# A change to a kernel

A Trainium2 kernel in Tile for eight cores. Each change is traced through the code before it is run; then its result is given, and at the end why.

## The reference

~~~python
import numpy as np
import jax
import jax.numpy as jnp
def _softmax(x, axis=-1):
    return jax.nn.softmax(x, axis=axis)
def _gelu(x):
    return jax.nn.gelu(x, approximate=True)
def _silu(x):
    return jax.nn.silu(x)
def _sigmoid(x):
    return jax.nn.sigmoid(x)
def _layernorm(x, axis=-1, eps=1e-05):
    m = jnp.mean(x, axis=axis, keepdims=True)
    v = jnp.var(x, axis=axis, keepdims=True)
    return (x - m) / jnp.sqrt(v + eps)
def _scatter_add(tgt, idx, src, axis=0):
    return tgt.at[idx].add(src)
def _segment_sum(src, seg, n):
    return jax.ops.segment_sum(src, seg, n)
kernel_name = 'mk_seq_postln_d1_jaxref_r8_d1ba2f'
def setup_float32(seed: int=0):
    np.random.seed(seed)
    _w = jnp.asarray
    def _L0_attn_setup():
        import jax, jax.numpy as jnp
        import numpy as np
        HIDDEN = 512
        NUM_HEADS = 32
        HEAD_DIM = HIDDEN // NUM_HEADS
        def _fp8_roundtrip(x):
            return x.astype(jnp.float8_e4m3fn).astype(jnp.float32)
        key = jax.random.key(0)
        ks = jax.random.split(key, 10)
        B, S = (2, 512)
        hidden_states = jax.random.normal(ks[0], (B, S, HIDDEN), dtype=jnp.float32)
        scale = 0.02
        def lin(kw, kb):
            w = jax.random.normal(kw, (HIDDEN, HIDDEN), dtype=jnp.float32) * scale
            b = jax.random.normal(kb, (HIDDEN,), dtype=jnp.float32) * scale
            return (w, b)
        wq, bq = lin(ks[1], ks[2])
        wk, bk = lin(ks[3], ks[4])
        wv, bv = lin(ks[5], ks[6])
        wl, bl = lin(ks[7], ks[8])
        wq, bq = (_fp8_roundtrip(wq), _fp8_roundtrip(bq))
        wk, bk = (_fp8_roundtrip(wk), _fp8_roundtrip(bk))
        wv, bv = (_fp8_roundtrip(wv), _fp8_roundtrip(bv))
        return {'hidden_states': hidden_states, 'wq': wq, 'bq': bq, 'wk': wk, 'bk': bk, 'wv': wv, 'bv': bv, 'wl': wl, 'bl': bl}
    _L0_attn_in = _L0_attn_setup()
    def _L0_ffn_setup():
        import jax, jax.numpy as jnp
        import numpy as np
        import math
        B, S, IN, OUT = (4, 256, 512, 512)
        E, R, K = (8, 64, 128)
        SCALE = 64.0 / 64.0
        MULTIPLIER = 1.0
        key = jax.random.key(0)
        ks = jax.random.split(key, 6)
        return {'x': jax.random.normal(ks[0], (B, S, IN), jnp.float32), 'W_org': jax.random.normal(ks[1], (OUT, IN), jnp.float32) * 0.02, 'lora_down': jax.random.normal(ks[2], (E, IN, R), jnp.float32) * 0.02, 'lora_up': jax.random.normal(ks[3], (E, R, OUT), jnp.float32) * 0.02, 'lora_keys': jax.random.normal(ks[4], (E, K), jnp.float32), 'Wq': jax.random.normal(ks[5], (K, IN), jnp.float32) * 0.02}
    _L0_ffn_in = _L0_ffn_setup()
    _d = {'L0_attn_hidden_states': _L0_attn_in['hidden_states'], 'L0_attn_wq': _L0_attn_in['wq'], 'L0_attn_bq': _L0_attn_in['bq'], 'L0_attn_wk': _L0_attn_in['wk'], 'L0_attn_bk': _L0_attn_in['bk'], 'L0_attn_wv': _L0_attn_in['wv'], 'L0_attn_bv': _L0_attn_in['bv'], 'L0_attn_wl': _L0_attn_in['wl'], 'L0_attn_bl': _L0_attn_in['bl'], 'L0_ffn_W_org': _L0_ffn_in['W_org'], 'L0_ffn_lora_down': _L0_ffn_in['lora_down'], 'L0_ffn_lora_up': _L0_ffn_in['lora_up'], 'L0_ffn_lora_keys': _L0_ffn_in['lora_keys'], 'L0_ffn_Wq': _L0_ffn_in['Wq']}
    _x0 = _d['L0_attn_hidden_states']
    _d['L0_attn_hidden_states'] = jax.random.normal(jax.random.fold_in(jax.random.key(0), 1), (4, 256, 512), dtype=_x0.dtype)
    del _x0
    return _d
def reference_float32(L0_attn_hidden_states, L0_attn_wq, L0_attn_bq, L0_attn_wk, L0_attn_bk, L0_attn_wv, L0_attn_bv, L0_attn_wl, L0_attn_bl, L0_ffn_W_org, L0_ffn_lora_down, L0_ffn_lora_up, L0_ffn_lora_keys, L0_ffn_Wq):
    def _L0_attn_ref(hidden_states, wq, bq, wk, bk, wv, bv, wl, bl):
        import jax, jax.numpy as jnp
        import numpy as np
        HIDDEN = 512
        NUM_HEADS = 32
        HEAD_DIM = HIDDEN // NUM_HEADS
        def _fp8_roundtrip(x):
            return x.astype(jnp.float8_e4m3fn).astype(jnp.float32)
        B, S, E = hidden_states.shape
        H, D = (NUM_HEADS, HEAD_DIM)
        q = (hidden_states @ wq.T + bq).reshape(B, S, H, D)
        k = (hidden_states @ wk.T + bk).reshape(B, S, H, D)
        v = (hidden_states @ wv.T + bv).reshape(B, S, H, D)
        latent = hidden_states @ wl.T + bl
        scores = jnp.einsum('bshd,bstd->bsht', q, k) / np.sqrt(D).astype(np.float32)
        probs = jax.nn.softmax(scores, axis=-1)
        context = jnp.einsum('bsht,bstd->bshd', probs, v).reshape(B, S, E)
        return context
    def _L0_ffn_ref(x, W_org, lora_down, lora_up, lora_keys, Wq):
        import jax, jax.numpy as jnp
        import numpy as np
        import math
        B, S, IN, OUT = (4, 256, 512, 512)
        E, R, K = (8, 64, 128)
        SCALE = 64.0 / 64.0
        MULTIPLIER = 1.0
        base = jnp.einsum('bsi,oi->bso', x, W_org)
        q = jnp.einsum('bi,ki->bk', x.mean(axis=1), Wq)
        scores = jnp.einsum('bk,ek->be', q, lora_keys) / math.sqrt(K)
        coeffs = jax.nn.softmax(scores, axis=-1)
        h = jnp.einsum('bsi,eir->bser', x, lora_down)
        delta = jnp.einsum('be,bser,ero->bso', coeffs, h, lora_up)
        return base + delta * (SCALE * MULTIPLIER)
    x = L0_attn_hidden_states
    x = _layernorm(x + _L0_attn_ref(x, L0_attn_wq, L0_attn_bq, L0_attn_wk, L0_attn_bk, L0_attn_wv, L0_attn_bv, L0_attn_wl, L0_attn_bl), axis=-1)
    x = _layernorm(x + _L0_ffn_ref(x, L0_ffn_W_org, L0_ffn_lora_down, L0_ffn_lora_up, L0_ffn_lora_keys, L0_ffn_Wq), axis=-1)
    return x
_drawn_inputs = setup_float32
def setup_float32(seed=0):
    import zlib
    import numpy as np
    out = dict(_drawn_inputs(seed))
    spreads = {}
    factors = {'L0_attn_wq': 3.133,
     'L0_attn_bq': 8.0,
     'L0_attn_wk': 2.825,
     'L0_attn_bk': 8.0,
     'L0_attn_bv': 8.0,
     'L0_ffn_lora_keys': 8.0,
     'L0_ffn_Wq': 8.0}
    for name, (base, spread) in spreads.items():
        noise = np.random.default_rng([zlib.crc32(name.encode()), seed]).standard_normal(out[name].shape)
        drawn = base * np.exp(spread * noise) if base else spread * noise
        out[name] = jnp.asarray(drawn.astype(out[name].dtype))
    for name, factor in factors.items():
        out[name] = (out[name] * factor).astype(out[name].dtype)
    return out
def setup_inputs():
    return {k: jnp.asarray(v).astype(jnp.bfloat16) for k, v in setup_float32(0).items()}
def reference(**inputs):
    out = reference_float32(**{k: v.astype(jnp.float32) for k, v in inputs.items()})
    return jax.tree.map(lambda v: v.astype(jnp.bfloat16), out)
~~~

## The kernel

This version passes the check below.

~~~python
from contextlib import ExitStack
from itertools import product
import concourse.bass as bass
import concourse.tile as tile
from concourse import mybir
from concourse.libnrt import get_dma_mask_from_physical, logical_to_physical_core_id
from concourse.masks import make_identity
BF = mybir.dt.bfloat16
F32 = mybir.dt.float32
ACT = mybir.ActivationFunctionType
ALU = mybir.AluOpType
AX = mybir.AxisListType
ET = mybir.EngineType
MESH = ("core_a", "core_b")
EPS = 1e-5
def input_shard_spec():
    return {"L0_attn_hidden_states": (MESH, "hbm", None)}
def _route(arm, rank):
    node = arm.logical - arm.logical % 8 + rank
    phys = logical_to_physical_core_id(node)
    return phys % 8, arm.pa.rid, get_dma_mask_from_physical(arm.pa.phys, phys)
def kernel(tc: tile.TileContext, ins: dict, outs: list) -> None:
    nc = tc.nc
    x_d = ins["L0_attn_hidden_states"][:].flatten_outer_dims()
    w_d = ins["L0_attn_wq"][:].rearrange("(p c) i -> p c i", c=4)
    wo_d = ins["L0_ffn_W_org"][:]
    down_d = ins["L0_ffn_lora_down"][:]
    up_d = ins["L0_ffn_lora_up"][:]
    keys_d = ins["L0_ffn_lora_keys"][:]
    fq_d = ins["L0_ffn_Wq"][:]
    out_d = outs[0][:].flatten_outer_dims()
    with tc.sbuf_pool(name="sb", bufs=1) as sb, tc.psum_pool(name="ps", bufs=1) as psp:
        keep = [psp.tile([128, 512], F32, name="bank%d" % b) for b in range(4)]
        early = tc.psum_pool(name="early", bufs=1)
        pool = early.__enter__()
        bank = [pool.tile([128, 512], F32, name="early%d" % b)[:] for b in range(4)]
        bank += [b[:] for b in keep]
        half = [b.bitcast(BF) for b in bank]
        recv = sb.tile([128, 8], F32, name="recv")
        gath = [sb.tile([128, 512], BF, name="gath%d" % r) for r in range(8)]
        mine = sb.tile([128, 512], BF, name="mine")
        coll = tc.collective(
            replica_groups=[list(range(8))],
            shared_outs=[recv[:]] + [g[:] for g in gath[1:]],
            sems=8,
        )
        order = tc.manual_schedule(engines={ET.PE, ET.Activation, ET.DVE, ET.SP, ET.Pool})
        with order, ExitStack() as stack:
            x = sb.tile([128, 512], BF, name="x")
            w0 = sb.tile([128, 4, 512], BF, name="w0")
            wt = {j: sb.tile([128, 4, 512], BF, name="wt%d" % j) for j in (1, 2)}
            wz = sb.tile([128, 512], BF, name="wz")
            nc.vector.memset(wz[:], 0.0)
            bias = [sb.tile([128, 512], BF, name="bias%d" % j) for j in range(3)]
            for j in range(3):
                nc.vector.memset(bias[j][:], 0.0)
            center = sb.tile([128, 128], BF, name="center")
            nc.vector.memset(center[:], -1.0 / 512.0)
            ident = sb.tile([128, 128], BF, name="ident")
            make_identity(nc, ident[:])
            nc.sync.dma_start(out=x[:], in_=x_d)
            for c in (slice(0, 1), slice(1, 2), slice(2, 4)):
                nc.sync.dma_start(out=w0[:, c], in_=w_d[:, c])
            nc.scalar.preload_act_table_set("natural_log_exp_and_others")
            for j, c in enumerate("qkv"):
                nc.gpsimd.dma_start(out=bias[j][0:1, :], in_=ins["L0_attn_b" + c][:].unsqueeze(0))
            fq = sb.tile([128, 512], BF, name="fq")
            keys = sb.tile([8, 128], BF, name="keys")
            wo = sb.tile([128, 4, 512], BF, name="wo")
            down = sb.tile([128, 8, 4, 64], BF, name="down")
            up = sb.tile([128, 4, 512], BF, name="up")
            for j, c in ((1, "k"), (2, "v")):
                nc.sync.dma_start_transpose(out=wt[j][:], in_=ins["L0_attn_w" + c][:])
            for c in range(4):
                nc.sync.dma_start(out=wo[:, c], in_=wo_d[c * 128 : c * 128 + 128])
            nc.sync.dma_start(out=fq[:], in_=fq_d)
            nc.sync.dma_start(out=keys[:], in_=keys_d)
            for e in (slice(0, 4), slice(4, 8)):
                nc.sync.dma_start(
                    out=down[:, e].rearrange("p e c r -> p e (c r)"),
                    in_=down_d[e].rearrange("e (p c) r -> p e (c r)", c=4),
                )
            for c in (slice(0, 2), slice(2, 4)):
                nc.sync.dma_start(
                    out=up[:, c],
                    in_=up_d.rearrange("e r o -> (e r) o").rearrange("(c p) o -> p c o", p=128)[:, c],
                )
            eps = sb.tile([128, 1], F32, name="eps")
            nc.vector.memset(eps[:], EPS)
            V = sb.tile([128, 32, 17], BF, name="V")
            nc.vector.memset(V[:, :, 16:17], 1.0)
            pmask = sb.tile([128, 2], F32, name="pmask")
            nc.vector.tensor_reduce(
                out=pmask[:],
                in_=ident[:].rearrange("p (a par d) -> p par a d", par=2, d=16),
                axis=AX.XY,
                op=ALU.add,
            )
            def vcopy(out, in_):
                nc.vector.tensor_copy(out=out, in_=in_)
            def acopy(out, in_):
                nc.scalar.copy(out=out, in_=in_)
            def busy(b, n, cols=512):
                for _ in range(n):
                    nc.tensor.matmul(
                        bank[b][:, 0:cols], lhsT=wz[:, 0:128], rhs=wz[:, 0:cols],
                        start=True, stop=True,
                    )
            PS = {(0, 0): 4, (0, 1): 5, (1, 0): 6, (1, 1): 7, (2, 0): 0, (2, 1): 1}
            TB = {(0, 0): 0, (0, 1): 2, (1, 0): 0, (1, 1): 2, (2, 0): 0, (2, 1): 2}
            ps = {
                key: bank[b][:, 0:256].rearrange("p (c n) -> p c n", c=2) for key, b in PS.items()
            }
            def bias_mm(j, hf, start):
                nc.tensor.matmul(
                    ps[j, hf],
                    lhsT=ident[:, 0:1].to_broadcast([128, 128]),
                    rhs=bias[j][:].rearrange("p (q c) -> p c q", c=4)[:, hf * 2 : hf * 2 + 2],
                    start=start,
                    stop=not start,
                )
            busy(7, 32, 64)
            xT = sb.tile([128, 4, 128], BF, name="xT")
            xTj = sb.tile([128, 4, 128], BF, name="xTj")
            hx = [half[b][:, 0:512].rearrange("p (c n) -> p c n", c=4) for b in range(8)]
            for ic in range(4):
                nc.tensor.transpose(
                    hx[4 + ic // 2][:, ic % 2, :], x[:, ic * 128 : (ic + 1) * 128], ident[:]
                )
            vcopy(xT[:, 0:2], hx[4][:, 0:2])
            acopy(xT[:, 2:4], hx[5][:, 0:2])
            for ic in range(4):
                nc.gpsimd.tensor_copy(
                    out=xTj[:, ic].rearrange("p (j tb r) -> p j tb r", j=4, tb=4),
                    in_=xT[:, ic].rearrange("p (tb j r) -> p j tb r", tb=4, j=4),
                )
            wT = {}
            def trans_w(j, hf):
                for g in range(8):
                        k, ic = (g // 4, g % 4) if hf == 0 else (g % 2, g // 2)
                        hb = half[TB[j, hf] + ic // 2].rearrange("p (i k m) -> p i k m", i=4, k=2)
                        nc.tensor.transpose(
                            hb[:, ic % 2, k, :],
                            w0[:, hf * 2 + k, ic * 128 : (ic + 1) * 128],
                            ident[:],
                        )
                wT[j, hf] = sb.tile([128, 4, 2, 128], BF, name="wT%d%d" % (j, hf))
            def evac_w(j, hf, part, eng=None):
                b = TB[j, hf] + part
                (eng or (vcopy, acopy)[part])(
                    wT[j, hf][:, part * 2 : part * 2 + 2].rearrange("p i k m -> p (i k m)"),
                    half[b][:, 0:512],
                )
            hd = [sb.tile([128, 32, 16], BF, name="hd%d" % j) for j in range(2)]
            def proj_mm(j, hf, first=False, last=True, ics=range(4)):
                for ic in ics:
                    nc.tensor.matmul(
                        ps[j, hf],
                        lhsT=(xTj if j == 2 else xT)[:, ic, :],
                        rhs=wT[j, hf][:, ic] if j == 0 else wt[j][:, ic].rearrange(
                            "p (q c) -> p c q", c=4
                        )[:, hf * 2 : hf * 2 + 2],
                        start=first and ic == 0,
                        stop=last and ic == 3,
                    )
            def proj_hd(j, hf):
                if j < 2:
                    out = hd[j][:, :, hf * 8 : hf * 8 + 8].rearrange("p t (c q) -> p c q t", c=2)
                else:
                    out = V[:, :, 0:16].rearrange("p t (q c) -> p c q t", c=4)
                    out = out[:, hf * 2 : hf * 2 + 2]
                high = half[PS[j, hf]][:, 1:512:2]
                nc.vector.transpose(
                    out=out, in_=high.rearrange("p (c h q) -> p c q h", c=2, q=4)
                )
            def dT(j, jj, b, k):
                nc.tensor.transpose(
                    hx[b][:, k, :],
                    hd[j][:, jj * 8 : jj * 8 + 8, :].rearrange("p t d -> p (t d)"),
                    ident[:],
                )
            trans_w(0, 0)
            evac_w(0, 0, 0)
            evac_w(0, 0, 1)
            busy(7, 1, 256)
            busy(7, 1, 64)
            trans_w(0, 1)
            evac_w(0, 1, 0, acopy)
            evac_w(0, 1, 1, vcopy)
            proj_mm(0, 0, first=True, last=False)
            bias_mm(0, 0, False)
            proj_hd(0, 0)
            proj_mm(0, 1, first=True, last=False)
            bias_mm(0, 1, False)
            proj_hd(0, 1)
            bias_mm(1, 0, True)
            proj_mm(1, 0)
            proj_hd(1, 0)
            bias_mm(1, 1, True)
            proj_mm(1, 1)
            proj_hd(1, 1)
            qs = sb.tile([128, 4, 4, 2, 32], BF, name="qs")
            hq = [hx[4 + g][:, 0:2].rearrange("p j (tb h) -> p j tb h", tb=4) for g in range(2)]
            for jj in range(4):
                dT(0, jj, 4 + jj // 2, jj % 2)
            for e in range(2):
                nc.vector.tensor_scalar(
                    out=qs[:, 0:2, :, e], in0=hq[0], scalar1=pmask[:, e : e + 1], scalar2=None,
                    op0=ALU.mult,
                )
                nc.scalar.activation(
                    qs[:, 2:4, :, e], hq[1], ACT.Copy, scale=pmask[:, e : e + 1]
                )
            ks = sb.tile([128, 4, 128], BF, name="ks")
            bias_mm(2, 0, True)
            for jj in range(4):
                dT(1, jj, 6 + jj // 2, jj % 2)
            vcopy(ks[:, 0:2], hx[6][:, 0:2])
            acopy(ks[:, 2:4], hx[7][:, 0:2])
            proj_mm(2, 0)
            proj_hd(2, 0)
            S = [bank[4 + rg] for rg in range(4)]
            for rg2, j, tb, rg1 in product(range(2), range(4), range(4), range(2)):
                rg = rg2 * 2 + rg1
                p, c = tb % 2 * 64, tb // 2 * 128 + j * 32
                nc.tensor.matmul(
                    S[rg][p : p + 64, c : c + 32],
                    lhsT=qs[rg * 32 : rg * 32 + 32, j, tb],
                    rhs=ks[rg * 32 : rg * 32 + 32, j, tb * 32 : tb * 32 + 32],
                    start=j == 0 and tb < 2,
                    stop=False,
                    skip_group_check=True,
                )
            nm = sb.tile([128, 4, 8], BF, name="nm")
            P = [sb.tile([128, 2, 128], BF, name="P%d" % rg) for rg in range(4)]
            PT = sb.tile([128, 4, 2, 128], BF, name="PT")
            def neg_max(rg):
                nc.vector.tensor_reduce(
                    out=nm[:, rg, :],
                    in_=S[rg][:, 0:256].rearrange("p (s t) -> p s t", t=32),
                    axis=AX.X,
                    op=ALU.max,
                    negate=True,
                )
            def sub_max(rg, act=True):
                nc.tensor.matmul(
                    S[rg][:, 0:256],
                    lhsT=ident[:],
                    rhs=nm[:, rg, :].unsqueeze(2).to_broadcast([128, 8, 32]),
                    start=False,
                    stop=True,
                    skip_group_check=True,
                )
                if act:
                    exp_p(rg)
            def exp_p(rg):
                nc.scalar.activation(
                    P[rg][:].rearrange("p b m -> p (b m)"), S[rg][:, 0:256], ACT.Exp, scale=0.25
                )
            def trans_p(rg):
                for e in range(2):
                    nc.tensor.transpose(hx[4 + rg][:, e, :], P[rg][:, e, :], ident[:])
            def context(rg):
                for e in range(2):
                    for tb in range(4):
                        for j in range(4):
                            a = rg * 2 + e
                            nc.tensor.matmul(
                                O[tb * 32 : tb * 32 + 32, j, a * 64 : a * 64 + 17],
                                lhsT=PT[j * 32 : j * 32 + 32, rg, tb // 2].rearrange(
                                    "p (g h) -> p g h", g=4
                                )[:, tb % 2 * 2 + e],
                                rhs=V[j * 32 : j * 32 + 32, tb * 8 + a, :],
                                start=True,
                                stop=True,
                            )
            bias_mm(2, 1, True)
            proj_mm(2, 1, ics=range(2))
            for rg in range(4):
                neg_max(rg)
                sub_max(rg)
                if rg < 2:
                    proj_mm(2, 1, ics=(rg + 2,))
            trans_p(0)
            trans_p(1)
            proj_hd(2, 1)
            early.__exit__(None, None, None)
            mid = tc.psum_pool(name="mid", bufs=1)
            O = mid.__enter__().tile([128, 4, 512], F32, name="O")
            vcopy(PT[:, 0], hx[4][:, 0:2])
            trans_p(2)
            vcopy(PT[:, 1], hx[5][:, 0:2])
            acopy(PT[:, 2], hx[6][:, 0:2])
            trans_p(3)
            vcopy(PT[:, 3], hx[7][:, 0:2])
            for rg in range(4):
                context(rg)
            cc = stack.enter_context(coll)
            sem_x, sem_g = cc.sems[0], cc.sems
            kps = bank[4][:, 256:272]
            for k in range(4):
                nc.tensor.matmul(
                    kps[:, k * 4 : k * 4 + 4],
                    lhsT=keys[:],
                    rhs=ident[0:8, (k // 2 + k) % 2 : 8 : 2],
                    start=True,
                    stop=True,
                )
            keysT = sb.tile([128, 2, 2, 4], BF, name="keysT")
            nc.scalar.activation(
                keysT[:].rearrange("p k m c -> p (k m c)"), kps, ACT.Copy,
                scale=128.0**-0.5 / 256.0,
            )
            xv = x[:].rearrange("p (h d) -> p h d", d=16)
            dh = [slice(0, 8), slice(8, 16)]
            Y = [keep[2 + hf][:, 0:256].rearrange("p (h d) -> p h d", d=8) for hf in range(2)]
            def trans_wo(c, b):
                for oc in range(4):
                    nc.tensor.transpose(hx[b][:, oc, :], wo[:, oc, c::4], ident[:])
            def evac_wo(c, b):
                acopy(woT[:, c], half[b][:, 0:512])
            for hf in range(2):
                nc.tensor.matmul(
                    Y[hf], lhsT=ident[:], rhs=xv[:, :, dh[hf]], start=True, stop=False
                )
            gps = keep[1][:, 320:384].rearrange("p (c e) -> p c e", c=4)
            gT = sb.tile([128, 4, 16], BF, name="gT")
            for c in range(4):
                nc.tensor.matmul(
                    gps[:, c, :],
                    lhsT=fq[:, c::4],
                    rhs=keysT[:].rearrange("p k m c -> p (k m c)"),
                    start=True,
                    stop=True,
                )
            acopy(gT[:], gps)
            woT = sb.tile([128, 4, 512], BF, name="woT")
            for c in range(2):
                trans_wo(c, 4 + c)
                evac_wo(c, 4 + c)
            high = O[:].rearrange("p j (a d) -> p (j a) d", d=64).bitcast(BF)[:, :, 1:34:2]
            raw = sb.tile([128, 17, 32], BF, name="raw")
            rinv = sb.tile([128, 32], BF, name="rinv")
            for ds in (slice(16, 17), slice(0, 8), slice(8, 16)):
                nc.vector.transpose(out=raw[:, ds], in_=high[:, :, ds].rearrange("p a d -> p d a"))
                if ds.start == 0:
                    with nc.allow_low_precision(reason="the context is rounded to bfloat16"):
                        nc.vector.reciprocal(rinv[:], raw[:, 16])
            mid.__exit__(None, None, None)
            ctx = sb.tile([128, 32, 16], BF, name="ctx")
            late = tc.psum_pool(name="late", bufs=1)
            pool = late.__enter__()
            bank = [pool.tile([128, 512], F32, name="late%d" % b)[:] for b in range(4)]
            bank += [b[:] for b in keep]
            half = [b.bitcast(BF) for b in bank]
            hx = [h[:, 0:512].rearrange("p (c n) -> p c n", c=4) for h in half]
            gcp = bank[1][:, 320:384].rearrange("p (c e) -> p c e", c=4)
            gc = sb.tile([128, 4, 16], BF, name="gc")
            st = sb.tile([128, 2, 6], F32, name="sta")
            YT = [bank[2 + q][:, 0:256].rearrange("p (c n) -> p c n", c=2) for q in range(2)]
            for c in range(4):
                nc.tensor.matmul(
                    YT[c // 2][:, c % 2], lhsT=x[:, c::4], rhs=ident[:], start=c % 2 == 0, stop=False,
                    skip_group_check=True,
                )
            for hf in range(2):
                ds = dh[hf]
                nc.vector.tensor_tensor(
                    out=ctx[:, :, ds].rearrange("p h d -> p d h"),
                    in0=raw[:, ds],
                    in1=rinv[:].unsqueeze(1).to_broadcast([128, 8, 32]),
                    op=ALU.mult,
                )
                nc.tensor.matmul(
                    Y[hf], lhsT=ident[:], rhs=ctx[:, :, ds], start=False, stop=True
                )
                if hf == 0:
                    nc.tensor.matmul(gcp, lhsT=ident[:], rhs=gT[:], start=True, stop=False)
                    for c in range(4):
                        nc.tensor.matmul(
                            gcp,
                            lhsT=center[:],
                            rhs=gT[:, c : c + 1, :].to_broadcast([128, 4, 16]),
                            start=False,
                            stop=c == 3,
                        )
                    acopy(gc[:], gcp)
            for c in range(4):
                nc.tensor.matmul(
                    YT[c // 2][:, c % 2], lhsT=ctx[:].rearrange("p h d -> p (h d)")[:, c::4], rhs=ident[:],
                    start=False, stop=True, skip_group_check=True,
                )
            yT = sb.tile([128, 4, 128], BF, name="yT")
            for q in range(2):
                acopy(yT[:, q * 2 : q * 2 + 2], YT[q])
            trans_wo(2, 0)
            trans_wo(3, 1)
            for hf in range(2):
                nc.vector.bn_stats(out=st[:, hf, :], in_=keep[2 + hf][:, 0:256])
            mv = sb.tile([128, 2], F32, name="mva")
            nc.vector.bn_aggr(out=mv[:], in_=st[:])
            lv = sb.tile([128, 2], F32, name="lv")
            r = sb.tile([128, 1], BF, name="r")
            negm = sb.tile([128, 1], BF, name="negm")
            nc.scalar.activation(lv[:, 0:1], mv[:, 1:2], ACT.Ln, bias=eps[:])
            nc.scalar.activation(r[:], lv[:, 0:1], ACT.Exp, scale=-0.5)
            nc.vector.tensor_scalar(
                out=negm[:], in0=mv[:, 0:1], scalar1=-1.0, scalar2=None, op0=ALU.mult
            )
            yg = bank[0][:, 256:272]
            ygs = sb.tile([128, 16], BF, name="ygs")
            sc = bank[1][:, 256:272]
            part = sb.tile([128, 8], F32, name="part")
            def center_y(q):
                nc.tensor.matmul(
                    YT[q],
                    lhsT=negm[:].to_broadcast([128, 128]),
                    rhs=ident[:].unsqueeze(1).to_broadcast([128, 2, 128]),
                    start=False,
                    stop=True,
                    skip_group_check=True,
                )
            center_y(0)
            for c in range(4):
                nc.tensor.matmul(yg, lhsT=yT[:, c], rhs=gc[:, c], start=c == 0, stop=c == 3)
            center_y(1)
            vcopy(ygs[:], yg)
            ycT = sb.tile([128, 4, 128], BF, name="ycT")
            for q in range(2):
                acopy(ycT[:, q * 2 : q * 2 + 2], YT[q])
            nc.tensor.matmul(
                sc, lhsT=r[:].to_broadcast([128, 128]), rhs=ygs[:], start=True, stop=True
            )
            vcopy(part[0:64, :], sc[0:64, 0:8])
            vcopy(part[64:128, :], sc[64:128, 8:16])
            eps2 = sb.tile([128, 1], F32, name="eps2")
            nc.vector.tensor_scalar(
                out=eps2[:], in0=mv[:, 1:2], scalar1=EPS, scalar2=EPS, op0=ALU.add, op1=ALU.mult
            )
            for c in (2, 3):
                for q in range(2):
                    cols = slice(q * 256, q * 256 + 256)
                    vcopy(woT[:, c, cols], half[c - 2][:, cols])
            n_x = None
            for arm in tc.SwitchCoreId([ET.Pool], n=128):
                pid, rid, mask = _route(arm, (arm.logical % 8) ^ 1)
                mask &= -mask
                n_x = bin(mask).count("1")
                cc.remote_dma(
                    recv[:], part[:], remote_sem=sem_x, pid=pid, routing_id=rid, dma_engine_mask=mask
                )
            cc.wait_inc(sem_x, n_x, acquire=[recv[:]])
            tot = sb.tile([128, 8], F32, name="tot")
            gm = sb.tile([128, 1], F32, name="gm")
            nc.vector.tensor_tensor_reduce(
                out=tot[:], in0=part[:], in1=recv[:], scale=-1.0, scalar=3.0e38,
                op0=ALU.add, op1=ALU.min, accum_out=gm[:],
            )
            ge = sb.tile([128, 8], F32, name="ge")
            gs = sb.tile([128, 1], F32, name="gs")
            h = sb.tile([128, 512], BF, name="h")
            for hf, b in enumerate((2, 3)):
                for ic in range(4):
                    nc.tensor.matmul(
                        bank[b][:, 0:256].rearrange("p (e r) -> p e r", e=4),
                        lhsT=ycT[:, ic, :],
                        rhs=down[:, hf * 4 : hf * 4 + 4, ic, :],
                        start=ic == 0,
                        stop=ic == 3,
                    )
                if hf:
                    nc.scalar.activation(
                        ge[:], tot[:], ACT.Exp, bias=gm[:], scale=-1.0, accum_out=gs[:]
                    )
                (acopy, vcopy)[hf](h[:, hf * 256 : hf * 256 + 256], bank[b][:, 0:256])
            hb = [hx[b][:, 0, :] for b in (4, 5, 0, 1)]
            def base_mm(ic, hf):
                nc.tensor.matmul(
                    Y[hf],
                    lhsT=ycT[:, ic, :],
                    rhs=woT[:, ic].rearrange("p (h d) -> p h d", d=16)[:, :, dh[hf]],
                    start=False,
                    stop=False,
                    skip_group_check=True,
                )
            def trans_h(c):
                nc.tensor.transpose(hb[c], h[:, c * 128 : c * 128 + 128], ident[:])
            base_mm(0, 0)
            trans_h(0)
            trans_h(1)
            base_mm(0, 1)
            base_mm(1, 0)
            base_mm(1, 1)
            trans_h(2)
            trans_h(3)
            base_mm(2, 0)
            base_mm(3, 0)
            base_mm(2, 1)
            base_mm(3, 1)
            cf = sb.tile([128, 4], F32, name="cf")
            nc.vector.reciprocal(gs[:], gs[:])
            nc.scalar.activation(cf[:], ge[:, 0:4], ACT.Copy, scale=gs[:])
            hT = [sb.tile([128, 128], BF, name="hT%d" % c) for c in range(4)]
            for c in (0, 2):
                nc.vector.tensor_scalar(
                    out=hT[c][:],
                    in0=hb[c],
                    scalar1=ge[:, c : c + 1],
                    scalar2=gs[:],
                    op0=ALU.mult,
                    op1=ALU.mult,
                )
                nc.scalar.activation(
                    hT[c + 1][:], hb[c + 1], ACT.Copy, scale=cf[:, c + 1 : c + 2]
                )
            st2 = sb.tile([128, 2, 6], F32, name="stb")
            def up_mm(c, hf):
                nc.tensor.matmul(
                    Y[hf],
                    lhsT=hT[c][:],
                    rhs=up[:, c].rearrange("p (h d) -> p h d", d=16)[:, :, dh[hf]],
                    start=False,
                    stop=c == 3,
                    skip_group_check=True,
                )
            for c, hf in ((0, 0), (0, 1), (1, 0), (2, 0), (3, 0), (1, 1), (2, 1), (3, 1)):
                up_mm(c, hf)
            ubf = sb.tile([128, 32, 16], BF, name="ubf")
            for hf in range(2):
                nc.vector.bn_stats(out=st2[:, hf, :], in_=keep[2 + hf][:, 0:256])
            acopy(ubf[:, :, dh[0]], Y[0])
            mv2 = sb.tile([128, 2], F32, name="mvb")
            nc.vector.bn_aggr(out=mv2[:], in_=st2[:])
            r2 = sb.tile([128, 1], F32, name="r2")
            vcopy(ubf[:, :, dh[1]], Y[1])
            nc.scalar.activation(lv[:, 1:2], mv2[:, 1:2], ACT.Ln, bias=eps2[:])
            nc.scalar.activation(r2[:], lv[:, 1:2], ACT.Exp, scale=-0.5)
            nc.vector.tensor_scalar(
                out=mine[:],
                in0=ubf[:].rearrange("p h d -> p (h d)"),
                scalar1=mv2[:, 0:1],
                scalar2=r2[:],
                op0=ALU.subtract,
                op1=ALU.mult,
            )
            for arm in tc.SwitchCoreId([ET.Pool, ET.SP, ET.Activation], n=128):
                rk = arm.logical % 8
                if rk:
                    if rk % 2 == 0:
                        nc.gpsimd.tensor_copy(out=mine[0:1, 0:1], in_=mine[0:1, 0:1])
                    pid, rid, mask = _route(arm, 0)
                    cc.remote_dma(
                        gath[rk][:], mine[:], remote_sem=sem_g[rk], pid=pid, routing_id=rid,
                        dma_engine_mask=mask,
                    )
                else:
                    nc.sync.dma_start(out=out_d[0:128, :], in_=mine[:])
                    for k, s in enumerate((1, 3, 5, 4, 7, 2, 6)):
                        src = logical_to_physical_core_id(arm.logical + s)
                        n = bin(get_dma_mask_from_physical(src, arm.pa.phys)).count("1")
                        cc.wait_inc(sem_g[s], n, acquire=[gath[s][:]])
                        q = nc.scalar if k in (1, 3) else nc.sync
                        q.dma_start(out=out_d[s * 128 : (s + 1) * 128, :], in_=gath[s][:])
            late.__exit__(None, None, None)
~~~

## The check

Each version is built for the chip and then run in the instruction-level simulator with its race detector on. The run must end, and the outputs must be finite and agree with the reference within bounds. A version can fail by a data race, a semaphore race, a deadlock, NaN or inf, wrong values, a read of memory that it has not written, or a refusal by the build. The simulator fills memory that was never written with NaN and refuses most reads of bytes that still belong to an earlier tile. Tile gives a tile its slot at its first write; tiles of one tag take their slots in the order in which the code first writes them, while other ready work may be reordered; a deadlock over slots is found when the kernel is built.

## Change 1, to the kernel above

~~~diff
--- before.py
+++ after.py
@@ -347,6 +347,7 @@
                     with nc.allow_low_precision(reason="the context is rounded to bfloat16"):
                         nc.vector.reciprocal(rinv[:], raw[:, 16])
             mid.__exit__(None, None, None)
+            ctd = sb.tile([128, 16, 32], BF, name="ctd")
             ctx = sb.tile([128, 32, 16], BF, name="ctx")
             late = tc.psum_pool(name="late", bufs=1)
             pool = late.__enter__()
@@ -366,13 +367,13 @@
             for hf in range(2):
                 ds = dh[hf]
                 nc.vector.tensor_tensor(
-                    out=ctx[:, :, ds].rearrange("p h d -> p d h"),
+                    out=ctd[:, ds],
                     in0=raw[:, ds],
                     in1=rinv[:].unsqueeze(1).to_broadcast([128, 8, 32]),
                     op=ALU.mult,
                 )
                 nc.tensor.matmul(
-                    Y[hf], lhsT=ident[:], rhs=ctx[:, :, ds], start=False, stop=True
+                    Y[hf], lhsT=ident[:], rhs=ctd[:, ds].rearrange("p d h -> p h d"), start=False, stop=True
                 )
                 if hf == 0:
                     nc.tensor.matmul(gcp, lhsT=ident[:], rhs=gT[:], start=True, stop=False)
@@ -387,7 +388,7 @@
                     acopy(gc[:], gcp)
             for c in range(4):
                 nc.tensor.matmul(
-                    YT[c // 2][:, c % 2], lhsT=ctx[:].rearrange("p h d -> p (h d)")[:, c::4], rhs=ident[:],
+                    YT[c // 2][:, c % 2], lhsT=ctd[:, c * 4 : c * 4 + 4].rearrange("p d h -> p (d h)"), rhs=ident[:],
                     start=False, stop=True, skip_group_check=True,
                 )
             yT = sb.tile([128, 4, 128], BF, name="yT")
~~~

### Trace

1. The diff, hunk by hunk.
 - Hunk 1 adds an SBUF tile `ctd` [128, 16, 32] bf16, 1024 bytes per partition, own name, pool `sb`. `ctx` stays declared.
 - Hunk 2 redirects the VectorE product from `ctx[:, :, ds]` (viewed d, h) to `ctd[:, ds]`. It also changes the `Y[hf]` matmul's rhs from `ctx[:, :, ds]` to `ctd[:, ds].rearrange("p d h -> p h d")`. The banks are `keep[2]` and `keep[3]`.
 - Hunk 3 changes the stationary operand of the four `YT` matmuls from `ctx` flattened h-major with `[:, c::4]` to `ctd[:, c*4 : c*4+4]` flattened d-major. The banks are late 2 and 3.

2. Space and the unused tile. `ctd` is 1 KiB per partition, a small growth. `ctx` is now never written or read; could the build object? A tile takes its slot at first write, and `gath[0]` is likewise declared and never touched on any path (`shared_outs` uses `gath[1:]`, sends skip rank 0). Nothing here fails.

3. The VectorE write. `out=ctd[:, ds]` is [128, 8, 32], `in0=raw[:, ds]` is [128, 8, 32], and `in1` broadcasts to [128, 8, 32]. The shapes agree. For hf=0, ds=0..7 writes d rows 0 to 7; for hf=1, rows 8 to 15. All 16 rows are written before the `YT` context loop, which follows the hf loop. Operands are bf16 in SBUF starting at partition 0, so they share a quadrant as the Trainium skill's VectorE page advises.

4. The `Y` matmul. The rhs view is p, h (32, step 1), d (8, step 32), so element (h, d) is `ctd[d0+d, h]`, equal to the former `ctx[h, d0+d]`. The out is `Y[hf]`, viewed (h=32, d=8), 256 fp32, within one bank. The x part used `xv[:, :, dh[hf]]` in the same (h, d) order. Does the strided moving operand break anything? Dim 0 remains the partition; later dims are element steps. The values of `Y` are unchanged.

5. Ordering. Tile derives the dependency of each matmul on the `ctd` write from the access; the hf=1 write touches other rows than the hf=0 matmul reads. No new semaphore and no new bank appears. `YT` still opens with `start=c % 2 == 0` on the x matmuls and accumulates with `start=False`, so the has_written state is as before. This closes the race and stale-bit questions.

6. The `YT` stationary operand: which channel sits in column m? With `i = h*16 + d`, the old `[:, c::4]` picks i = 4m + c, hence h = m//4 and d = 4*(m%4) + c. The new slice flattens (d h): m = dd*32 + h, with d = 4c + dd, hence channel h*16 + 4c + dd.

7. By hand, c=0:
 - m=0: old channel 0 (h=0, d=0); new h=0, d=0, channel 0. They agree.
 - m=1: old channel 4 (h=0, d=4); new h=1, d=0, channel 16.
 - m=64: old channel 256 (h=16, d=0); new dd=2, h=0, channel 2.
 - m=127: old channel 508; new dd=3, h=31, channel 499.
 For c=3, m=127: old channel 511; new h=31, d=15, channel 511. m=0: old channel 3; new h=0, d=12, channel 12.

8. Could the other operands follow the new order? The x term in the same bank still uses `lhsT=x[:, c::4]`, channel 4m + c. `gps` uses `fq[:, c::4]`, `trans_wo` uses `wo[:, oc, c::4]`, and `down` is loaded with `"e (p c) r -> p e (c r)"`, c=4, so row 4p + c. All remain at 4m + c. Thus partition m of `YT[c]` holds x of channel 4m + c plus context of a different channel. Both shapes are [128, 128], so nothing refuses it.

9. Size of the error. `yT` feeds the gate scores, and `ycT` feeds `base_mm` and the `down` matmuls. The residual in `Y` and the statistics stay right. Context is a softmax average of values of spread about 0.45 plus a bias, so a few tenths against x of unit spread. Permuting it gives an error of perhaps 0.4 in each entry of y, and through `W_org` (0.02 times sqrt 512, about 0.45) roughly 0.2 on outputs of unit spread. That is far above bfloat16 rounding, and everything stays finite.

10. Forecast. Legality, space, order and initialisation hold. The certain fault on every schedule is the channel permutation of the context in `YT`, giving finite, wrong outputs.

Verdict before the run: it gives wrong values (chance of passing: 3 in 100).

### Result

The version gave wrong values.

~~~text
AssertionError: relative error 1.193602e-01 > 2e-2
assert 0.11936015276895691 < 0.02
~~~

## Trying a fix

Steps 6 to 8 found it: `ctd[:, c * 4 : c * 4 + 4]`, flattened d-major, misorders the context columns against channel 4m + c. The message's relative error 0.119, above 2e-2, fits. The repair must read rows `c::4` with h outer and d inner.

~~~diff
--- before.py
+++ after.py
@@ -389,5 +389,5 @@
             for c in range(4):
                 nc.tensor.matmul(
-                    YT[c // 2][:, c % 2], lhsT=ctd[:, c * 4 : c * 4 + 4].rearrange("p d h -> p (d h)"), rhs=ident[:],
+                    YT[c // 2][:, c % 2], lhsT=ctd[:, c::4].rearrange("p d h -> p h d"), rhs=ident[:],
                     start=False, stop=True, skip_group_check=True,
                 )
~~~

Column m = 4h + k now reads `ctd[4k + c, h]`, channel 16h + 4k + c = 4m + c, matching `x[:, c::4]` and the later operands. The remaining risk is a build refusal of a stationary operand with two free dimensions, steps 1 and 128. `qs[rg * 32 : rg * 32 + 32, j, tb]` already passes two, though contiguous ones. Counts, banks, order and space stay as they were. Chance of passing: 88 in 100.

The patched version was refused by the build.

~~~text
AssertionError: matmul: the stationary operand (lhsT) lowers to [[512, 128], [1, 32], [128, 4]], which must be a [K, M] pattern with exactly one free dimension (got 3 dims including the partition dim); slice or rearrange lhsT so its free dims merge (the compiler back end: "RHS AP can only have one free dimension")
~~~

### A second try, on top of the first

The run shows the column order was the right cause, but the first patch fell short in form. The message says `lhsT` lowers to [[512, 128], [1, 32], [128, 4]], while a stationary operand may have one free dimension. Column 4h + k of `ctd[:, c::4]` lies at offset 32c + 128k + h, so h steps 1 over 32 and k steps 128 over 4, and these never merge. No slice of the d-major tile gives channel 4m + c at one step; `ctx`, h-major, does: offset 4m + c, step 4. A repair can supply that layout while the VectorE product and the `Y` matmuls keep `ctd`. One `acopy` into the still declared `ctx`, before the `YT` loop, supplies it; reordering `x`, `fq`, `wo` and `down` instead would touch far more.

~~~diff
--- before.py
+++ after.py
@@ -387,7 +387,8 @@
                         )
                     acopy(gc[:], gcp)
+            acopy(ctx[:].rearrange("p h d -> p d h"), ctd[:])
             for c in range(4):
                 nc.tensor.matmul(
-                    YT[c // 2][:, c % 2], lhsT=ctd[:, c::4].rearrange("p d h -> p h d"), rhs=ident[:],
+                    YT[c // 2][:, c % 2], lhsT=ctx[:].rearrange("p h d -> p (h d)")[:, c::4], rhs=ident[:],
                     start=False, stop=True, skip_group_check=True,
                 )
~~~

The `lhsT` is the passing kernel's own form, with one free dimension. The copy moves `ctd[d, h]` to `ctx[h, d]` in bfloat16 without rounding, over all 512 elements, after both products in program order. It waits only on VectorE, and the `YT` matmuls wait on it, so no cycle forms. The space grows by 1 KiB for `ctd`. The strided moving operand of `Y` already passed the build; what remains is an unseen further fault. Chance of passing: 96 in 100.

The patched version passed the check.

The pass bears out the channel order, and the patch cures the fault; it was not run on a chip. "The run shows the column order was the right cause" is false: a build refusal tests no values. Nor "must" a repair read rows `c::4` of `ctd`. "It waits only on VectorE" omits `acopy(gc[:], gcp)`, ahead in ScalarE's order and waiting on TensorE. Given up: `YT` reading `ctd` directly, for one added copy.

## Why change 1 failed

The rule, from the code: every term that differs from channel to channel and is summed into one PSUM partition must use the same channel order. Before the change, `ctx` stored as (h, d) and sliced `c::4` gave the order of `x[:, c::4]`. Of the 512 pairs of c and m, only two agree under the change, channels 0 and 511. The arithmetic is fixed by the access patterns, so a chip would produce wrong values as well; not run.

The trace in hindsight. The forecast was right. Steps 6 to 8 decided it, and the sample channels 16, 2, 499, 511 and 12 recount correctly.

Step 9 has two false phrases. "in each entry of y": channels 0 and 511 keep their own context, as step 7's own samples show; step 8's "plus context of a different channel" is false for the same two. "the statistics stay right": true of `st`, taken before `base_mm`, but `st2` reads `keep[2 + hf]` after the wrong terms were added.

Its "roughly 0.2" was an estimate. The failing run reached the comparison of values, so the legality and ordering doubts of steps 2 to 5 brought no failure. The patched version keeps the `ctd` product and the permuted rhs of `Y`, and it passed.

To carry over. When a tile is re-laid out so that a strided slice becomes contiguous, compute the channel held by a middle column under both flattenings and compare it with every operand that accumulates into, or contracts against, the same partitions. If the order must be restored in the stationary operand, check that its free dimensions merge into one.
